# A change to a kernel

A Trainium2 kernel in raw Bass. Each change is traced through the code before it is run; then its result is given, and at the end why.

## The inputs

From the reference program:

~~~python
kernel_name = 'mk_prb_d4_jaxref_r8_0833a0'
~~~

The reference program's inputs, by name, type and shape:

~~~text
L0_attn_X: float32 [8, 256, 256]
L0_attn_Wq: float32 [256, 256]
L0_attn_bq: float32 [256]
L0_attn_Wk: float32 [256, 256]
L0_attn_bk: float32 [256]
L0_attn_Wv: float32 [256, 256]
L0_attn_bv: float32 [256]
L0_attn_Wo: float32 [256, 256]
L0_attn_bo: float32 [256]
L0_ffn_Wg: float32 [16, 256]
L0_ffn_W1: float32 [16, 176, 256]
L0_ffn_W3: float32 [16, 176, 256]
L0_ffn_W2: float32 [16, 256, 176]
L0_ffn_Ws1: float32 [352, 256]
L0_ffn_Ws3: float32 [352, 256]
L0_ffn_Ws2: float32 [256, 352]
L1_attn_Wq: float32 [256, 2048]
L1_attn_Wk: float32 [256, 512]
L1_attn_Wv: float32 [256, 512]
L1_attn_Wo: float32 [2048, 256]
L1_ffn_w_gate_up: float32 [2048, 256]
L1_ffn_w_down: float32 [256, 1024]
L2_attn_Wq: float32 [256, 256]
L2_attn_Wk: float32 [256, 256]
L2_attn_Wv: float32 [256, 256]
L2_attn_Wo: float32 [256, 256]
L2_attn_norm_w: float32 [256]
L2_ffn_norm_w: float32 [256]
L2_ffn_gate_w: float32 [32, 256]
L2_ffn_w13: float32 [32, 256, 256]
L2_ffn_w2: float32 [32, 128, 256]
L2_ffn_shared_gate_w: float32 [256, 128]
L2_ffn_shared_up_w: float32 [256, 128]
L2_ffn_shared_down_w: float32 [128, 256]
L3_attn_Wq: float32 [256, 256]
L3_attn_bq: float32 [256]
L3_attn_Wk: float32 [256, 256]
L3_attn_bk: float32 [256]
L3_attn_Wv: float32 [256, 256]
L3_attn_bv: float32 [256]
L3_attn_Wo: float32 [256, 256]
L3_attn_bo: float32 [256]
L3_ffn_router_w: float32 [64, 256]
L3_ffn_router_bias: float32 [64]
L3_ffn_gate_w: float32 [64, 64, 256]
L3_ffn_up_w: float32 [64, 64, 256]
L3_ffn_down_w: float32 [64, 256, 64]
L3_ffn_sh_gate_w: float32 [2, 256, 256]
L3_ffn_sh_up_w: float32 [2, 256, 256]
L3_ffn_sh_down_w: float32 [2, 256, 256]
~~~

## The kernel

This version passes the check below. Parts that the changes do not touch are left out, as marked.

~~~python
from contextlib import ExitStack
import numpy as np
import concourse.bass as bass
from concourse import mybir
STAGES = "0a,0f,1a,1f,2a,2f,3a,3f".split(",")
ALU = mybir.AluOpType
ACT = mybir.ActivationFunctionType
F32 = mybir.dt.float32
BF16 = mybir.dt.bfloat16
F32R = mybir.dt.float32r
I32 = mybir.dt.int32
AX_X = mybir.AxisListType.X
P = 128
D = 256
KD = D // P
SEQ = 256
NB = 8
TOK = NB * SEQ
NT = TOK // P
QT = SEQ // P
# ... lines 21 to 23 left out
SMALL = ("wq", "wk", "wv", "wo", "bq", "bk", "bv", "bo")
CONSTS = ("ident", "cmask", "cmask01", "before", "ones")
class Chain:
    def __init__(self, eng, sem, base=0):
        self.eng, self.sem, self.base, self.count = eng, sem, base, 0
# ... lines 29 to 32 left out
class Space:
    def __init__(self, nc, ctx, name):
        self.nc, self.ctx, self.name = nc, ctx, name
        self.sems = []
        ctx.callback(self.close)
    def sb(self, name, shape, dtype=F32):
        return self.ctx.enter_context(self.nc.sbuf_tensor(f"{self.name}_{name}", shape, dtype))
    def ps(self, name, shape, dtype=F32):
        return self.ctx.enter_context(self.nc.psum_tensor(f"{self.name}_{name}", shape, dtype))
    def sem(self, name):
        self.sems.append(self.nc.alloc_semaphore(name=f"{self.name}_{name}"))
        return self.sems[-1]
    def close(self):
# ... lines 46 to 55 stand in the diff
    with nc.Block() as block:
        @block.gpsimd
        def _(pool):
            nc.gpsimd.memset(zeros[:, :], 0.0).then_inc(zeroed, 1)
        @block.sync
        def _(sync):
# ... lines 62 to 67 stand in the diff
            for at in range(0, rows.shape[1], step):
                sync.dma_start(rows[:, at:at + step], zeros[:, :]).then_inc(cleared, 16)
def store(nc, out, const):
    with ExitStack() as ctx:
        store_all(nc, Space(nc, ctx, "store"), out, const)
# ... lines 73 to 79 left out
def normalize(nc, name, src, const, xn, xT, eps, rms, w_dram=None, add_src=False):
    with ExitStack() as ctx:
        sp = Space(nc, ctx, name)
# ... lines 83 to 97 left out
        w_in = sp.sem("w_in")
        chain = sp.sem("chain")
        ident = const["ident"]
        with nc.Block() as block:
# ... lines 102 to 144 left out
            def _(act):
                act.wait_ge(chain, 1)
                act.wait_ge(var_ready, 1)
                nc.scalar.activation(std[:, :], tmp[:, :], ACT.Sqrt, bias=epsb[:, 0:1]).then_inc(std_ready, 1)
                if w_dram is not None:
                    act.wait_ge(w_in, 16)
                for t in range(NT):
                    act.wait_ge(turned, t + 1)
                    if w_dram is None:
                        nc.scalar.activation(xT[:, :, t * P:(t + 1) * P], pT[t % 2][:, :, :],
                                             ACT.Copy).then_inc(copied, 1)
                    else:
                        for k in range(KD):
                            last = nc.scalar.activation(xT[:, k, t * P:(t + 1) * P], pT[t % 2][:, k, :],
                                                        ACT.Copy, scale=wcol[:, k:k + 1])
                        last.then_inc(copied, 1)
OOB = 65536.0
THR = 16
def dispatch_row(nc, xn, xg, n_rows, slot_d, t, j, dispatched):
    nc.gpsimd.indirect_dma_start(out=xg[:, :], out_offset=bass.IndirectOffsetOnAxis(ap=slot_d[:, t, j:j + 1], axis=0),
# ... lines 165 to 171 stand in the diff
        sp = Space(nc, ctx, name)
        w = sp.sb("w", [P, KD, E])
        bias = sp.sb("bias", [P, E])
# ... lines 175 to 204 left out
        w_in = sp.sem("w_in")
# ... lines 206 to 216 left out
        if blocks:
            passed = sp.sb("passed", [1, blocks[1], E])
            owner = sp.sb("owner", [1, blocks[1]])
        n_in = 4 + (bias_dram is not None)
        with nc.Block() as block:
            @block.sync
            def _(sync):
                sync.dma_start(w[:, :, :], w_dram).then_inc(w_in, 16)
                sync.dma_start(order[:, :], const["order_dram"][:, 0:E]).then_inc(w_in, 16)
                sync.dma_start(count_up[:, :], const["count_up_dram"]).then_inc(w_in, 16)
# ... lines 227 to 232 stand in the diff
            def _(pe):
                pe.wait_ge(w_in, 16 * n_in)
                for t in range(NT):
                    for k in range(KD):
                        last = nc.tensor.matmul(plog[t // per][:, t % per, :], xT[:, k, t * P:(t + 1) * P], w[:, k, :],
# ... lines 238 to 241 left out
                    nc.tensor.matmul(prank[i][:, :, :], const["before"][:, :], sel[:, i * per:(i + 1) * per, :],
                                     start=True, stop=True)
# ... lines 244 to 251 left out
            def _(dve):
# ... lines 253 to 266 left out
                def eight_best(to, of):
                    for t in range(NT):
                        nc.vector.max(to[:, t, :], of[:, t, :]).then_inc(chain, 1)
# ... lines 270 to 382 left out
def block_experts(nc, name, const, xn, wres, w_loaded, I, table, work, xg, y, slot, wt, K, wcol_dram=None,
                  y_out=None, rows_in=None):
    XR, YR, GR = 4, 4, 8
    parts = [(0, P)] if I == P else [(0, P), (P, I)]
# ... lines 387 to 393 left out
    with ExitStack() as ctx:
        sp = Space(nc, ctx, name)
# ... lines 396 to 423 left out
        def after(eng, sem, value):
            if value > 0:
                eng.wait_ge(sem, value)
        with nc.Block() as block:
# ... lines 428 to 455 left out
            def _(pe):
# ... lines 457 to 465 left out
                def turn_x(n):
                    after(pe, xT_ready, n - 1)
                    if work[n][0] == "routed":
                        r = turn[n]
                        pe.wait_ge(x_in[r % XR], 16 * (r // XR + 1))
                        rows = xs[r % XR][:, :]
                    else:
                        rows = xn[:, work[n][1], :]
# ... lines 474 to 513 left out
            def _(act):
                def copy_x(n):
# ... lines 516 to 519 left out
                    else:
                        for k in range(KD):
                            last = nc.scalar.activation(xgT[n % 2][:, k, :], pX[n % 2][:, k, :], ACT.Copy,
                                                        scale=wcol[:, k:k + 1])
# ... lines 524 to 581 left out
def gated_ffn(nc, name, const, xT, bank, n_pieces, cT=None, extra=None, combine=None):
# ... lines 583 to 588 left out
    with ExitStack() as ctx:
        sp = Space(nc, ctx, name)
# ... lines 591 to 613 left out
        w_in = [sp.sem(f"w_in{i}") for i in range(2)]
# ... lines 615 to 634 left out
        odd = n_pieces % 2
# ... lines 636 to 651 left out
        with nc.Block() as block:
            @block.sync
            def _(sync):
                def load(p, buf):
                    sync.dma_start(w[buf][:, :], bank[bass.ds(p, 1), :, :].rearrange("a p w -> p (a w)")
                                   ).then_inc(w_in[buf], 16)
                for half in range(2):
                    done = half * n_pieces
                    for buf in range(2):
                        if half:
                            sync.wait_ge(w_used, done - 1 + buf + (odd if buf == 0 else 0))
                        load(buf, buf)
                    if n_pieces // 2 > 1:
                        with sync.Fori(1, n_pieces // 2) as i:
                            for buf in range(2):
                                sync.wait_ge(w_used, 2 * i + (done + buf - 1))
                                load(2 * i + buf, buf)
                    if odd:
                        sync.wait_ge(w_used, done + n_pieces - 2)
                        load(n_pieces - 1, 0)
            @block.tensor
            def _(pe):
                def piece(half, p, buf, turn):
# ... lines 675 to 679 left out
                    def product(to, col, at, width):
                        parts = [(wp, xp, k) for k in range(KD) for wp, xp in ((wh, xh), (wh, xl), (wl, xh))]
# ... lines 682 to 758 left out
            if cT is not None:
                @block.gpsimd
                def _(pool):
                    def piece(half, p, buf, turn):
                        pool.wait_ge(w_in[buf], turn * 16 + 16 * (half * per_buf[buf] + 1))
                        pool.wait_ge(c_done, p * G + G * (half * n_pieces + 1 + (half and buf == 0 and odd)))
# ... lines 765 to 798 left out
            def _(dve):
# ... lines 800 to 830 left out
                for half in range(2):
                    def piece(p, buf, turn, more):
                        n = p + half * n_pieces
                        for g, (at, width) in enumerate(groups(half)):
# ... lines 835 to 840 left out
                            to = prod if cT is not None else hid[g]
# ... lines 842 to 864 left out
CAP = 32
# ... lines 866 to 869 left out
def slot_experts(nc, name, const, a, bank, xg, y, y_out, rows_in):
    NW, XR, YR = 4, 4, 4
    WB = KD * 2 * P + D
    S2 = 2 * CAP
    with ExitStack() as ctx:
        sp = Space(nc, ctx, name)
# ... lines 876 to 886 left out
        py = [sp.ps(f"py{i}", [P, 512]) for i in range(2)]
        pair_in = sp.sem("pair_in")
        w_in = [sp.sem(f"w_in{i}") for i in range(NW)]
# ... lines 890 to 901 left out
        def after(eng, sem, value):
            if value > 0:
                eng.wait_ge(sem, value)
        def cols(buf):
            return buf[:, 0:2 * S2].rearrange("p (j s) -> p j s", j=2)
        with nc.Block() as block:
# ... lines 908 to 926 left out
            def _(pe):
# ... lines 928 to 933 left out
                def hidden(q):
# ... lines 935 to 937 left out
                    for bank_of, at, done in ((pg, 0, g_done), (pu, P, u_done)):
# ... lines 939 to 944 left out
                        last.then_inc(done, 1)
# ... lines 946 to 997 left out
HS = 16
DH = D // HS
# ... lines 1000 to 1006 stand in the diff
    LEAD = 24
    ST = 3 * DH
# ... lines 1009 to 1018 stand in the diff
        v = sp.sb("v", [P, QT * KD, HC * VS])
        s = sp.sb("s", [P, RING, SC])
# ... lines 1021 to 1024 left out
        oT = [sp.sb(f"oT{i}", [P, KD, SEQ]) for i in range(2)]
        ring = [sp.ps(f"ring{i}", [P, 512]) for i in range(2)]
        ppT = [sp.ps(f"ppT{i}", [P, 512]) for i in range(2)]
# ... lines 1028 to 1034 stand in the diff
        hi_ready = sp.sem("hi_ready")
        lo_ready = sp.sem("lo_ready")
        hi_out = [sp.sem(f"hi_out{i}") for i in range(2)]
        lo_out = [sp.sem(f"lo_out{i}") for i in range(2)]
        stacked = [sp.sem(f"stacked{i}") for i in range(2)]
        v_done = sp.sem("v_done")
        v_ready = sp.sem("v_ready")
        s_done = sp.sem("s_done")
        max_ready = sp.sem("max_ready")
        exp_ready = sp.sem("exp_ready")
# ... lines 1045 to 1049 left out
        pv_done = sp.sem("pv_done")
        o_ready = sp.sem("o_ready")
        out_done = sp.sem("out_done")
# ... lines 1053 to 1065 stand in the diff
        SLOTS_ALL = range(-LEAD, NH + 4)
# ... lines 1067 to 1101 stand in the diff
                            sync.dma_start(to, of).then_inc(loaded, 16)
                    load(2 * c + 1, 0)
                    if c + 1 < NC:
# ... lines 1105 to 1113 stand in the diff
                    pool.wait_ge(inv_ready, H + 1)
                    for t, lo_, hi_ in spans:
                        rows = s[:, H % RING, lo_:hi_]
                        last = nc.gpsimd.tensor_tensor(rows, rows, rinv[:, H % RING, t:t + 1].broadcast_to([P, hi_ - lo_]),
                                                       ALU.mult)
                    last.then_inc(scaled, 1)
                    if H % 2:
                        send(H // 2)
            @block.tensor
            def _(pe):
# ... lines 1124 to 1135 stand in the diff
                    after(pe, hi_ready, sent["pieces"])
# ... lines 1137 to 1142 stand in the diff
                                                    wts["wv"][:, k, c * P:(c + 1) * P], start=(k == 0), stop=(k == KD - 1))
                    last.then_inc(v_done, 1)
                def scores(H):
# ... lines 1146 to 1157 stand in the diff
                        last = nc.tensor.transpose(ppT[H % 2][:, i * P:(i + 1) * P], s[:, H % RING, i * P:(i + 1) * P],
                                                   ident[:, :])
                    last.then_inc(turned, 1)
                def values(H):
                    b, h = divmod(H, HS)
                    c, j = divmod(h, HC)
                    pe.wait_ge(odd_copied if H % 2 else even_copied, H // 2 + 1)
                    if j == 0:
                        pe.wait_ge(v_ready, KD * b + c + 1)
                        after(pe, o_ready, b - 1)
                    first, final = j == 0, j == HC - 1
                    nc.tensor.matmul(pv[b % 2][:, c, :], v[:, c, j * P:(j + 1) * P], pT[H % 2][:, 0:SEQ],
                                     start=first, stop=final, skip_group_check=True)
                    last = nc.tensor.matmul(pv[b % 2][:, c, P:SEQ], v[:, KD + c, j * P:(j + 1) * P],
                                            pT[H % 2][:, SEQ:SC], start=False, stop=final, skip_group_check=True)
# ... lines 1173 to 1178 stand in the diff
                        for k in range(KD):
# ... lines 1180 to 1186 stand in the diff
                    i = piece_at(slot)
                    if i is not None:
                        piece(i)
                    if 0 <= slot < NH:
                        turn(slot)
                    for c in range(KD):
                        b = batch_at(slot - HC * c, 6)
                        if b is not None:
                            project_values(b, c)
                    b = batch_at(slot - HS - 2, 0)
                    if b is not None:
                        output(b)
                    if 0 <= slot - 1 < NH:
                        values(slot - 1)
            @block.scalar
            def _(act):
                def round_piece(i):
                    n, k = PIECES[i][1:]
# ... lines 1205 to 1211 stand in the diff
                    j = H % RING
                    for t, lo_, hi_ in spans:
                        last = nc.scalar.activation(s[:, j, lo_:hi_], s[:, j, lo_:hi_], ACT.Exp, scale=-1.0,
                                                    bias=nmax[:, j, t:t + 1], accum_out=rsum[:, j, t:t + 1])
                    last.then_inc(exp_ready, 1)
                def copy_p(H):
                    act.wait_ge(turned, H + 1)
                    nc.scalar.activation(pT[0][:, :], ppT[0][:, 0:SC], ACT.Copy).then_inc(even_copied, 1)
                def copy_o(b):
# ... lines 1221 to 1227 stand in the diff
                    i = piece_at(slot)
                    if i is not None:
                        round_piece(i)
                    if 0 <= slot < NH and slot % 2 == 0:
                        copy_p(slot)
                    b = batch_at(slot - HS, 0)
                    if b is not None:
                        copy_o(b)
            @block.vector
            def _(dve):
                def rest_piece(i):
# ... lines 1239 to 1245 stand in the diff
                    after(dve, pv_done, KD * (b - 1) + c + 1)
                    to = v[:, :, :].rearrange("p (t k) (j s) -> p t k j s", t=QT, j=HC)[:, :, c, :, 0:DH]
                    nc.vector.tensor_tensor(to, pj[:, 0:QT * P].rearrange("p (t j d) -> p t j d", t=QT, d=DH),
                                            bvb[:, c * P:(c + 1) * P].rearrange("p (j d) -> p j d", d=DH).unsqueeze(1)
                                            .broadcast_to([P, QT, HC, DH]), ALU.add).then_inc(v_ready, 1)
                def maxima(H):
# ... lines 1252 to 1254 left out
                    for t, lo_, hi_ in spans:
                        last = nc.vector.tensor_tensor_reduce(s[:, j, lo_:hi_], ring[H % 2][:, lo_:hi_],
                                                              const["cmask"][:, lo_:hi_], op0=ALU.add, scale=-scale,
# ... lines 1258 to 1262 left out
                def copy_p(H):
                    dve.wait_ge(turned, H + 1)
                    nc.vector.tensor_copy(pT[1][:, :], ppT[1][:, 0:SC]).then_inc(odd_copied, 1)
                def add_out(b):
                    dve.wait_ge(out_done, b + 1)
                    dve.wait_ge(bo_added, 1)
# ... lines 1269 to 1275 stand in the diff
                        inverse(slot + 2)
                    if 0 <= slot + 4 < NH:
                        maxima(slot + 4)
# ... lines 1279 to 1283 left out
                    for c in range(KD):
                        b = batch_at(slot - HC * c, 6)
                        if b is not None:
                            copy_values(b, c)
                    b = batch_at(slot - HS - 3, 0)
                    if b is not None:
                        add_out(b)
HL = 2
EL = D // HL
def linear_attention(nc, name, const, xT, w, o, resident, send):
    with ExitStack() as ctx:
        sp = Space(nc, ctx, name)
        wts = {n: sp.sb(n, [P, KD, D]) for n in ("wq", "wk", "wv")}
        cm = sp.sb("cm", [P, SC])
        xb = sp.sb("xb", [P, KD, SEQ])
        v = sp.sb("v", [P, QT, D])
        q = sp.sb("q", [P, HL, SEQ])
        k = sp.sb("k", [P, HL, SEQ])
        f = sp.sb("f", [P, HL, SEQ])
        a = sp.sb("a", [P, HL, SEQ])
# ... lines 1304 to 1315 left out
        w_in = sp.sem("w_in")
# ... lines 1317 to 1320 left out
        v_ready = sp.sem("v_ready")
# ... lines 1322 to 1331 left out
        tiles = [(h, t) for h in range(HL) for t in range(QT)]
        with nc.Block() as block:
            @block.sync
            def _(sync):
                for n in ("wq", "wk", "wv"):
                    sync.dma_start(wts[n][:, :, :], w[n]).then_inc(w_in, 16)
                sync.dma_start(cm[:, :], const["cmask01T_dram"]).then_inc(w_in, 16)
                for to, of, loaded in resident:
                    sync.dma_start(to, of).then_inc(loaded, 16)
            @block.gpsimd
            def _(pool):
                for b in range(NB):
                    pool.wait_ge(v_done, b + 1)
                    nc.gpsimd.tensor_copy(xb[:, :, :], xT[:, :, b * SEQ:(b + 1) * SEQ]).then_inc(xb_ready, 1)
# ... lines 1346 to 1348 left out
            def _(pe):
                def project_batch(b, first=False):
# ... lines 1351 to 1353 left out
                    for to, n, done in ((pk, "wk", k_done), (pq, "wq", q_done)):
# ... lines 1355 to 1360 left out
                        last.then_inc(done, 1)
                    if not first:
                        pe.wait_ge(v_ready, b)
                    for t in range(QT):
                        for c in range(KD):
                            last = nc.tensor.matmul(pv[:, t, :], xb[:, c, t * P:(t + 1) * P], wts["wv"][:, c, :],
                                                    start=(c == 0), stop=(c == KD - 1))
                    last.then_inc(v_done, 1)
                def attend(b):
# ... lines 1370 to 1376 left out
                    pe.wait_ge(v_ready, b + 1)
# ... lines 1378 to 1394 left out
            def _(act):
                with act.Fori(0, NB) as b:
# ... lines 1397 to 1407 left out
                    nc.scalar.activation(v[:, :, :], pv[:, :, :], ACT.Copy).then_inc(v_ready, 1)
                    act.wait_ge(chain, b * NCHAIN + 6)
                    for h, t in tiles:
                        nc.scalar.activation(up[:, h, t * P:(t + 1) * P], a[:, h, t * P:(t + 1) * P], ACT.Exp,
                                             bias=nmid[:, h, t:t + 1])
                        last = nc.scalar.activation(down[:, h, t * P:(t + 1) * P], a[:, h, t * P:(t + 1) * P], ACT.Exp,
                                                    bias=a[:, h, t * P + P // 2 - 1:t * P + P // 2], scale=-1.0)
# ... lines 1415 to 1452 left out
def project(nc, name, const, xT, w_dram):
    with ExitStack() as ctx:
        sp = Space(nc, ctx, name)
        w = sp.sb("w", [P, KD, D])
        po = [sp.ps(f"po{i}", [P, 2, D]) for i in range(4)]
        w_in = sp.sem("w_in")
        done = sp.sem("done")
        added = sp.sem("added")
        with nc.Block() as block:
# ... lines 1462 to 1465 left out
            def _(pe):
                pe.wait_ge(w_in, 16)
                for i in range(NT // 2):
# ... lines 1469 to 1474 left out
                    last.then_inc(done, 1)
            @block.vector
            def _(dve):
                for i in range(NT // 2):
                    dve.wait_ge(done, i + 1)
                    nc.vector.tensor_tensor(const["x"][:, 2 * i:2 * i + 2, :], const["x"][:, 2 * i:2 * i + 2, :],
                                            po[i % 4][:, :, :], ALU.add).then_inc(added, 1)
HQ = 16
HKV = 4
GQ = HQ // HKV
HB = GQ + 1
EH = 128
NBLK = 2 * HB * QT
NTT = NBLK // 4
def attention_mixed(nc, name, const, xT, w):
    scale = float(EH) ** -0.5
# ... lines 1491 to 1493 left out
    with ExitStack() as ctx:
        sp = Space(nc, ctx, name)
        wq = sp.sb("wq", [P, KD, HKV, GQ * EH])
        wk = sp.sb("wk", [P, KD, HKV * EH])
        wv = sp.sb("wv", [P, KD, HKV * EH])
        wo = sp.sb("wo", [P, HQ, D])
# ... lines 1500 to 1530 left out
        ppT = sp.ps("ppT", [P, 512])
        pout = sp.ps("pout", [P, QT, D])
        w_in = sp.sem("w_in")
# ... lines 1534 to 1539 left out
        v_ready = sp.sem("v_ready")
# ... lines 1541 to 1567 left out
        def after(eng, sem, value):
            if value > 0:
                eng.wait_ge(sem, value)
# ... lines 1571 to 1577 left out
        with nc.Block() as block:
            @block.sync
            def _(sync):
                sync.dma_start(wk[:, :, :], w["wk"]).then_inc(w_in, 16)
                sync.dma_start(wv[:, :, :], w["wv"]).then_inc(w_in, 16)
                sync.dma_start(wq[:, :, :, :], w["wq"]).then_inc(w_in, 16)
                for to, n in ((cos, "cos"), (sin, "sin"), (decay, "decay"), (wo, "wo")):
                    sync.dma_start(to[:, :, :], w[n]).then_inc(w_in, 16)
# ... lines 1586 to 1605 left out
            def _(pe):
                sent = {"keys": 0, "decays": 0, "values": 0}
# ... lines 1608 to 1642 left out
                def turn(n, m):
# ... lines 1644 to 1651 left out
                    for c in range(4):
                        blk = 4 * m + c
                        kind, h, t = blk // (HB * QT), blk // QT % HB, blk % QT
                        last = nc.tensor.transpose(pt[:, c * P:(c + 1) * P], src[:, kind, t, h, :], ident[:, :])
                    last.then_inc(tt_done, 1)
                def scores(H):
# ... lines 1658 to 1660 left out
                    of = tt[n % 2]
                    for kind, bank, read, done in ((0, pS, max_ready, s_done), (1, pG, g_read, g_done)):
                        after(pe, read, H)
                        nc.tensor.matmul(bank[:, 0:P], of[:, kind, h, 0, :], of[:, kind, GQ, 0, :], start=True, stop=True)
                        nc.tensor.matmul(bank[:, P:SC], of[:, kind, h, 1, :], of[:, kind, GQ, :, :],
                                         start=True, stop=True).then_inc(done, 1)
# ... lines 1667 to 1672 left out
                def values(H):
                    of = v[H // GQ % 4]
                    pe.wait_ge(pT_read, H + 1)
                    pe.wait_ge(v_ready, H // GQ + 1)
# ... lines 1677 to 1723 left out
            def _(act):
                def split(bank):
                    return bank[:, :].rearrange("p (h e) -> p h e", e=EH)
                def gates(b, t):
# ... lines 1728 to 1732 left out
                    if t == QT - 1:
                        act.wait_ge(k_read, QT * (b + 1))
                        nc.scalar.activation(gate[:, :, :, :], gate[:, :, :, :], ACT.Ln, bias=1.0).then_inc(gate_ready, 1)
                def decay_exps(b, t):
# ... lines 1737 to 1740 left out
                    nc.scalar.activation(down[b % 2][:, t, :, :], split(pkd), ACT.Exp, scale=-1.0).then_inc(decay_ready, 1)
# ... lines 1742 to 1759 left out
                def copy_values(n):
                    act.wait_ge(v_done, n + 1)
                    after(act, oT_done, GQ * (n - 3))
                    nc.scalar.activation(v[n % 4][:, :, :], pv, ACT.Copy).then_inc(v_ready, 1)
# ... lines 1764 to 1768 left out
                def exps(H):
                    act.wait_ge(max_ready, H + 1)
                    j = H % GQ
                    for t, (lo, hi) in enumerate(spans):
                        last = nc.scalar.activation(s[j][:, lo:hi], s[j][:, lo:hi], ACT.Exp, scale=-1.0,
                                                    bias=nmax[j][:, t:t + 1], accum_out=rsum[j][:, t:t + 1])
                    last.then_inc(exp_ready, 1)
                def copy_p(H):
                    act.wait_ge(pT_done, H + 1)
                    after(act, oT_done, H - 1)
                    nc.scalar.activation(pT[H % 2][:, :], ppT[:, 0:SC], ACT.Copy).then_inc(pT_read, 1)
                def copy_o(H):
                    act.wait_ge(oT_done, H + 1)
                    nc.scalar.activation(oT[H % 2][:, :], po[:, :], ACT.Copy, scale=0.5).then_inc(oT_read, 1)
# ... lines 1783 to 1887 left out
def program(nc, a, out):
    with ExitStack() as ctx:
        sp = Space(nc, ctx, "all")
        const = {"x": sp.sb("x", [P, NT, D])}
# ... lines 1892 to 1895 left out
        const["order_dram"] = a["order"]
        const["count_up_dram"] = a["count_up"]
        const["blocks_of_dram"] = a["blocks_of"]
# ... lines 1899 to 1905 stand in the diff
                    kept.sem("dispatched"), [kept.sem(f"y_out{i}") for i in range(4)])
        def sender(n_rows, slot_d, dispatched):
            return lambda i: dispatch_row(nc, xn, xg, n_rows, slot_d, i // 4, i % 4, dispatched)
        ALL_SENT = 16 * NT * 4
        with ExitStack() as layer:
            E, I, NBLK = 16, 176, 80
            kept = Space(nc, layer, "l0")
# ... lines 1913 to 1931 stand in the diff
                              wt, 4, y_out=y_out, rows_in=(dispatched, ALL_SENT))
            gated_ffn(nc, "f0", const, xT, a["L0_shared"], 3,
                      combine=(y[0:NBLK * P, :], slot, wt, 4, [(sem, 16 * NBLK // 4) for sem in y_out]))
        if "1a" in STAGES or "1f" in STAGES:
            normalize(nc, "n1", const["x"], const, xn, xT, 1e-5, False)
        if "1a" in STAGES:
            attention_mixed(nc, "a1", const, xT, {k: a["L1_" + k] for k in ("wq", "wk", "wv", "wo", "cos", "sin", "decay")})
        if "1f" in STAGES:
            gated_ffn(nc, "f1", const, xT, a["L1_bank"], 8)
        if "2a" in STAGES or "2f" in STAGES:
            normalize(nc, "n2", const["x"], const, xn, xT, 1e-5, False)
        with ExitStack() as layer:
            E, NBLK = 32, 96
            kept = Space(nc, layer, "l2")
            table = kept.sb("table", [1, NBLK], I32)
            slot_d, slot, wt, dispatched, y_out = slots(kept)
            w_loaded = kept.sem("w_loaded")
            o = kept.sb("o", [P, NT, D])
            fT = o[:, :, :].rearrange("p t d -> p (t d)").rearrange("p (k c) -> p k c", k=KD)
            normalize(nc, "n2f", xn, const, xn, fT, 1e-6, True, a["L2_ffn_norm"], add_src=True)
            route_slots(nc, "r2", const, fT, a["L2_gate"], E, 4, slot_d, slot, wt, cap=2 * TOK * 4 // E,
                        blocks=(table, NBLK))
            wres = kept.sb("wres", [P, E + 1, 6 * P])
            resident = [(wres[:, e:e + 11, :], a["L2_resident"][:, e:e + 11, :], w_loaded) for e in range(0, E + 1, 11)]
            linear_attention(nc, "a2", const, xT, {k: a["L2_" + k] for k in ("wq", "wk", "wv")}, o, resident,
                             sender(NBLK * P, slot_d, dispatched))
            normalize(nc, "n2o", o, const, o, xT, 1e-6, True, a["L2_attn_norm"])
            project(nc, "p2", const, xT, a["L2_wo"])
            work = [("shared", t, E) for t in range(NT // 2)] + [("routed", b) for b in range(NBLK)] + \
                [("shared", t, E) for t in range(NT // 2, NT)]
            block_experts(nc, "e2", const, xn, wres, [(w_loaded, 16 * len(resident))], P, table, work, xg, y, slot, wt, 4,
                          a["L2_ffn_norm"], rows_in=(dispatched, ALL_SENT))
        if "3a" in STAGES or "3f" in STAGES:
            normalize(nc, "n3", const["x"], const, xn, xT, 1e-5, False)
# ... lines 1966 to 1974 stand in the diff
                      combine=(y[0:NSLOT, :], slot, wt, 4, [(sem, 16 * SCH // 4) for sem in y_out]))
        store(nc, out, const)
def host_layout(inp):
    f = {k: np.asarray(v) for k, v in inp.items()}
    a = {"X": f["L0_attn_X"]}
    def bank(w1, w3, w2, expert_of):
        rows = w1.shape[0]
        n = -(-rows // P)
        E = int(expert_of.max()) + 1
        b = np.zeros((n, P, KD * 2 * P + D + P), np.float32)
        for p in range(n):
            r = slice(p * P, min((p + 1) * P, rows))
# ... lines 1987 to 1991 left out
            for part in range(PARTS if E > 1 else 0):
                b[p, :, KD * 2 * P + D:][part * E + expert_of[r], np.arange(m)] = 1.0
# ... lines 1994 to 1996 left out
    a["L1_bank"] = bank(gu[:n], gu[n:], f["L1_ffn_w_down"].T, np.zeros(n, np.int64))
# ... lines 1998 to 2001 left out
    for l in ("L0_", "L3_"):
# ... lines 2003 to 2010 left out
    E, I = f["L0_ffn_W1"].shape[:2]
    sh = f["L0_ffn_Ws1"].shape[0]
    a["L0_shared"] = bank(f["L0_ffn_Ws1"], f["L0_ffn_Ws3"], f["L0_ffn_Ws2"].T, np.zeros(sh, np.int64))
    def rows(w):
# ... lines 2015 to 2024 left out
    E, I = f["L2_ffn_w2"].shape[:2]
    w13 = f["L2_ffn_w13"].transpose(0, 2, 1)
    def resident(w1, w3, w2):
        n, I = w1.shape[:2]
        gu = np.concatenate([w1.transpose(0, 2, 1), w3.transpose(0, 2, 1)], 2)
        gu = gu.reshape(n, KD, P, 2 * I).transpose(2, 0, 1, 3).reshape(P, n, KD * 2 * I)
        parts = -(-I // P)
# ... lines 2032 to 2041 left out
    E, I = f["L3_ffn_gate_w"].shape[:2]
# ... lines 2043 to 2077 left out
~~~

## The check

Each version is built for the chip and then run in the instruction-level simulator with its race detector on. The run must end, and the outputs must be finite and agree with the reference within bounds. A version can fail by a data race, a semaphore race, a deadlock, NaN or inf, wrong values, a read of memory that it has not written, or a refusal by the build. The simulator fills memory that was never written with NaN and refuses most reads of bytes that still belong to an earlier tile.

## Change 1, to the kernel above

~~~diff
--- before.py
+++ after.py
@@ -46,10 +46,10 @@
         if self.sems:
             self.nc.clear_and_free_semaphores(self.sems)
             self.nc.all_engine_barrier()
-def setup(nc, x_dram, const, blank):
+def setup(nc, x_dram, const, blank, prefetch):
     with ExitStack() as ctx:
-        load_all(nc, Space(nc, ctx, "setup"), x_dram, const, blank)
-def load_all(nc, sp, x_dram, const, blank):
+        load_all(nc, Space(nc, ctx, "setup"), x_dram, const, blank, prefetch)
+def load_all(nc, sp, x_dram, const, blank, prefetch):
     loaded = sp.sem("loaded")
     zeroed = sp.sem("zeroed")
     rows, zeros, cleared = blank
@@ -62,6 +62,8 @@
             sync.dma_start(const["x"][:, :, :], x_dram.rearrange("b (s p) d -> p (b s) d", p=P)).then_inc(loaded, 16)
             for name in CONSTS:
                 sync.dma_start(const[name][:, :], const[name + "_dram"]).then_inc(loaded, 16)
+            for to, of, done in prefetch:
+                sync.dma_start(to, of).then_inc(done, 16)
             sync.wait_ge(loaded, 16 * (1 + len(CONSTS)))
             sync.wait_ge(zeroed, 1)
             step = zeros.shape[1]
@@ -165,7 +167,7 @@
                                  in_=xn[:, t, :], in_offset=None, bounds_check=n_rows - 1,
                                  oob_is_err=False).then_inc(dispatched, 16)
 def route_slots(nc, name, const, xT, w_dram, E, K, slot_d, slot, wt, groups=None, bias_dram=None,
-                renorm=True, cap=None, fixed=None, blocks=None, cleared=None):
+                renorm=True, cap=None, fixed=None, blocks=None, cleared=None, prefetch=()):
     per = min(NT, 512 // E)
     banks = NT // per
     with ExitStack() as ctx:
@@ -227,6 +229,8 @@
                 sync.dma_start(blocks_of[:, :], const["blocks_of_dram"]).then_inc(w_in, 16)
                 if bias_dram is not None:
                     sync.dma_start(bias[:, :], bias_dram[0, :].partition_broadcast(P)).then_inc(w_in, 16)
+                for to, of, loaded in prefetch:
+                    sync.dma_start(to, of).then_inc(loaded, 16)
                 if cleared:
                     sync.wait_ge(*cleared)
             @block.tensor
@@ -1000,7 +1004,23 @@
 HC = P // DH
 SC = P + SEQ
 VS = P + DH
-def attention_small(nc, name, const, xT, w, scale, qk_rows, send, resident=()):
+def small_weights(kept, w):
+    tiles = {n: kept.sb(n, [P, KD, D]) for n in ("wq", "wk", "wv", "wo")}
+    tiles |= {n: kept.sb(n, [P, KD]) for n in ("bq", "bk")}
+    tiles |= {n: kept.sb(n, [P, D]) for n in ("bv", "bo")}
+    loads = []
+    for loaded, names in ((kept.sem("qk_in"), ("wq", "bq", "wk", "bk")), (kept.sem("v_in"), ("wv", "bv")),
+                          (kept.sem("o_in"), ("wo", "bo"))):
+        for n in names:
+            if n in ("bv", "bo"):
+                loads.append((tiles[n][:, :], w[n][0, :].partition_broadcast(P), loaded))
+            elif n in ("bq", "bk"):
+                loads.append((tiles[n][:, :], w[n], loaded))
+            else:
+                loads.append((tiles[n][:, :, :], w[n], loaded))
+        tiles[names[0] + "_in"] = (loaded, 16 * len(names))
+    return tiles, loads
+def attention_small(nc, name, const, xT, wts, scale, qk_rows, send, resident=()):
     NH = NB * HS
     CHUNK = 2 * SEQ
     NC = TOK // CHUNK
@@ -1009,10 +1029,8 @@
     RING = 8
     with ExitStack() as ctx:
         sp = Space(nc, ctx, name)
-        wts = {n: sp.sb(n, [P, KD, D]) for n in ("wq", "wk", "wv", "wo")}
-        bias = [sp.sb(f"bias{i}", [P, KD]) for i in range(2)]
-        bvb = sp.sb("bvb", [P, D])
-        bob = sp.sb("bob", [P, D])
+        bias = [wts["bq"], wts["bk"]]
+        bvb, bob = wts["bv"], wts["bo"]
         hi = [sp.sb(f"hi{i}", [P, CHUNK], F32R) for i in range(2)]
         lo = [sp.sb(f"lo{i}", [P, CHUNK], F32R) for i in range(2)]
         stack = [[sp.sb(f"{n}s{i}", [P, HC // 2, SEQ], F32R) for i in range(2)] for n in "qk"]
@@ -1028,7 +1046,6 @@
         pv = [sp.ps(f"pv{i}", [P, KD, SEQ]) for i in range(2)]
         pj = sp.ps("pj", [P, 512])
         pend = sp.ps("pend", [P, QT, D])
-        w_in = sp.sem("w_in")
         v_zeroed = sp.sem("v_zeroed")
         bo_added = sp.sem("bo_added")
         piece_done = sp.sem("piece_done")
@@ -1053,13 +1070,16 @@
         added = sp.sem("added")
         ident = const["ident"]
         spans = ((0, 0, P), (1, P, SC))
-        PIECES = [(c, n, k) for c in range(NC) for n in range(2) for k in range(KD)]
+        first_banks = [ppT[0][:, :], ppT[1][:, :], pend[:, :, :].rearrange("p t d -> p (t d)")]
+        PIECES = [(c, n, k) for c in range(NC) for k in range(KD) for n in range(2)]
         def after(eng, sem, value):
             if value > 0:
                 eng.wait_ge(sem, value)
         def piece_at(slot):
             c, left = divmod(slot + LEAD, 2 * HS)
             return 4 * c + left // 3 if left % 3 == 0 and left < 12 and 0 <= c < NC else None
+        def piece_bank(i):
+            return first_banks[i] if i < len(first_banks) else pj[:, :]
         def batch_at(slot, ahead):
             b, left = divmod(slot + ahead, HS)
             return b if left == 0 and 0 <= b < NB else None
@@ -1067,35 +1087,32 @@
         with nc.Block() as block:
             @block.sync
             def _(sync):
-                for n in ("wq", "wk", "wv", "wo"):
-                    sync.dma_start(wts[n][:, :, :], w[n]).then_inc(w_in, 16)
-                for to, n in ((bias[0], "bq"), (bias[1], "bk")):
-                    sync.dma_start(to[:, :], w[n]).then_inc(w_in, 16)
-                for to, n in ((bvb, "bv"), (bob, "bo")):
-                    sync.dma_start(to[:, :], w[n][0, :].partition_broadcast(P)).then_inc(w_in, 16)
                 def store(i):
                     c, n, k = PIECES[i]
-                    for part, ready, tiles, out in ((0, hi_ready, hi, hi_out), (1, lo_ready, lo, lo_out)):
+                    heads = slice(HC * k, HC * (k + 1))
+                    for ready, tiles, out, parts in ((hi_ready, hi, hi_out, ((0, 2), (0, 1))[n]),
+                                                     (lo_ready, lo, lo_out, ((1,), (2,))[n])):
                         sync.wait_ge(ready, i + 1)
-                        sync.dma_start(qk_rows[n, part, k * P:(k + 1) * P, c * CHUNK:(c + 1) * CHUNK],
-                                       tiles[i % 2][:, :].bitcast(F32)).then_inc(out[i % 2], 16)
+                        for part in parts:
+                            sync.dma_start(qk_rows[n, heads, part, :, c * CHUNK:(c + 1) * CHUNK],
+                                           tiles[i % 2][:, :].bitcast(F32)).then_inc(out[i % 2], 16)
                 def load(b, half):
                     c = b // 2
                     for i in range(2):
-                        sync.wait_ge(hi_out[i], 16 * 2 * (c + 1))
-                        sync.wait_ge(lo_out[i], 16 * 2 * (c + 1))
+                        sync.wait_ge(hi_out[i], 16 * 2 * (2 * c + half + 1))
+                        sync.wait_ge(lo_out[i], 16 * (2 * c + half + 1))
                     after(sync, s_done, HS * b + HC * (half - 1))
-                    for n, parts in ((0, (0, 1, 0)), (1, (0, 0, 1))):
+                    for n in range(2):
                         for odd in range(2):
-                            for j, part in enumerate(parts):
-                                rows = qk_rows[n, part, half * P:(half + 1) * P, b * SEQ:(b + 1) * SEQ].rearrange(
-                                    "(a o d) t -> o d a t", o=2, d=DH)[odd]
-                                at = 64 * odd + DH * j
-                                sync.dma_start(stack[n][half][at:at + DH, :, :].bitcast(F32), rows).then_inc(stacked[half], 16)
-                for i in range(4):
-                    store(i)
+                            rows = qk_rows[n, HC * half + odd:HC * (half + 1):2, :, :, b * SEQ:(b + 1) * SEQ]
+                            sync.dma_start(stack[n][half][64 * odd:64 * odd + ST, :, :].bitcast(F32),
+                                           rows.rearrange("a j d t -> (j d) a t")).then_inc(stacked[half], 16)
+                store(0)
+                store(1)
+                load(0, 0)
+                store(2)
+                store(3)
                 for c in range(NC):
-                    load(2 * c, 0)
                     load(2 * c, 1)
                     if c == 0:
                         for to, of, loaded in resident:
@@ -1105,9 +1122,11 @@
                         for i in range(4 * c + 4, 4 * c + 8):
                             store(i)
                     load(2 * c + 1, 1)
+                    if c + 1 < NC:
+                        load(2 * c + 2, 0)
             @block.gpsimd
             def _(pool):
-                pool.wait_ge(w_in, 16 * 8)
+                pool.wait_ge(*wts["wo_in"])
                 nc.gpsimd.tensor_tensor(const["x"][:, :, :], const["x"][:, :, :],
                                         bob[:, :].unsqueeze(1).broadcast_to([P, NT, D]), ALU.add).then_inc(bo_added, 1)
                 for H in range(NH):
@@ -1124,12 +1143,13 @@
                 sent = {"pieces": 0, "values": 0}
                 def piece(i):
                     c, n, k_out = PIECES[i]
-                    after(pe, hi_ready, i)
-                    after(pe, lo_ready, i)
-                    after(pe, v_ready, sent["values"])
+                    if i > len(first_banks):
+                        after(pe, hi_ready, i)
+                        after(pe, lo_ready, i)
+                        after(pe, v_ready, sent["values"])
                     sent["pieces"] = i + 1
                     for k in range(KD):
-                        last = nc.tensor.matmul(pj[:, :], wts[("wq", "wk")[n]][:, k, k_out * P:(k_out + 1) * P],
+                        last = nc.tensor.matmul(piece_bank(i), wts[("wq", "wk")[n]][:, k, k_out * P:(k_out + 1) * P],
                                                 xT[:, k, c * CHUNK:(c + 1) * CHUNK], start=(k == 0), stop=(k == KD - 1))
                     last.then_inc(piece_done, 1)
                 def project_values(b, c):
@@ -1137,6 +1157,8 @@
                     after(pe, lo_ready, sent["pieces"])
                     after(pe, v_ready, KD * b + c)
                     sent["values"] = KD * b + c + 1
+                    if b == 0 and c == 0:
+                        pe.wait_ge(*wts["wv_in"])
                     for t in range(QT):
                         for k in range(KD):
                             last = nc.tensor.matmul(pj[:, t * P:(t + 1) * P], xT[:, k, b * SEQ + t * P:b * SEQ + (t + 1) * P],
@@ -1146,12 +1168,15 @@
                     b, h = divmod(H, HS)
                     half, a, r = h // HC, h % HC // 2, 64 * (h % 2)
                     if h % HC == 0:
-                        pe.wait_ge(stacked[half], 16 * 12 * (b + 1))
+                        pe.wait_ge(stacked[half], 16 * 4 * (b + 1))
                     after(pe, max_ready, H - 1)
                     q, k = (stack[n][half][r:r + ST, a, :] for n in range(2))
                     nc.tensor.matmul(ring[H % 2][:, 0:P], q[:, 0:P], k[:, 0:P], start=True, stop=True)
                     nc.tensor.matmul(ring[H % 2][:, P:SC], q[:, P:SEQ], k[:, :], start=True, stop=True).then_inc(s_done, 1)
                 def turn(H):
+                    if H == 0:
+                        pe.wait_ge(hi_ready, len(first_banks))
+                        pe.wait_ge(lo_ready, len(first_banks))
                     pe.wait_ge(scaled, H + 1)
                     after(pe, odd_copied if H % 2 else even_copied, H // 2)
                     for i in range(3):
@@ -1173,6 +1198,8 @@
                     if final:
                         last.then_inc(pv_done, 1)
                 def output(b):
+                    if b == 0:
+                        pe.wait_ge(*wts["wo_in"])
                     pe.wait_ge(o_ready, b + 1)
                     after(pe, added, b)
                     for t in range(QT):
@@ -1180,7 +1207,7 @@
                             last = nc.tensor.matmul(pend[:, t, :], oT[b % 2][:, k, t * P:(t + 1) * P], wts["wo"][:, k, :],
                                                     start=(k == 0), stop=(k == KD - 1))
                     last.then_inc(out_done, 1)
-                pe.wait_ge(w_in, 16 * 8)
+                pe.wait_ge(*wts["wq_in"])
                 for slot in SLOTS_ALL:
                     if 0 <= slot + 4 < NH:
                         scores(slot + 4)
@@ -1205,7 +1232,7 @@
                     act.wait_ge(piece_done, i + 1)
                     after(act, hi_out[i % 2], 16 * (i // 2))
                     after(act, lo_ready, i - 1)
-                    nc.scalar.activation(hi[i % 2][:, :], pj[:, :], ACT.Identity,
+                    nc.scalar.activation(hi[i % 2][:, :], piece_bank(i), ACT.Identity,
                                          bias=bias[n][:, k:k + 1]).then_inc(hi_ready, 1)
                 def exps(H):
                     act.wait_ge(max_ready, H + 1)
@@ -1221,7 +1248,7 @@
                     act.wait_ge(pv_done, KD * (b + 1))
                     after(act, out_done, b - 1)
                     nc.scalar.activation(oT[b % 2][:, :, :], pv[b % 2][:, :, :], ACT.Copy).then_inc(o_ready, 1)
-                act.wait_ge(w_in, 16 * 8)
+                act.wait_ge(*wts["wq_in"])
                 for slot in SLOTS_ALL:
                     if 0 <= slot + 3 < NH:
                         exps(slot + 3)
@@ -1239,7 +1266,7 @@
                     n, k = PIECES[i][1:]
                     dve.wait_ge(hi_ready, i + 1)
                     after(dve, lo_out[i % 2], 16 * (i // 2))
-                    nc.vector.scalar_tensor_tensor(out=lo[i % 2][:, :], in0=pj[:, :], scalar=bias[n][:, k:k + 1],
+                    nc.vector.scalar_tensor_tensor(out=lo[i % 2][:, :], in0=piece_bank(i), scalar=bias[n][:, k:k + 1],
                                                    in1=hi[i % 2][:, :], op0=ALU.add, op1=ALU.subtract).then_inc(lo_ready, 1)
                 def copy_values(b, c):
                     dve.wait_ge(v_done, KD * b + c + 1)
@@ -1269,7 +1296,8 @@
                     nc.vector.tensor_tensor(const["x"][:, 2 * b:2 * b + QT, :], const["x"][:, 2 * b:2 * b + QT, :],
                                             pend[:, :, :], ALU.add).then_inc(added, 1)
                 nc.vector.memset(v[:, :, :], 0.0).then_inc(v_zeroed, 1)
-                dve.wait_ge(w_in, 16 * 8)
+                dve.wait_ge(*wts["wq_in"])
+                dve.wait_ge(*wts["wv_in"])
                 dve.wait_ge(v_zeroed, 1)
                 for slot in SLOTS_ALL:
                     if 0 <= slot + 2 < NH:
@@ -1899,7 +1927,7 @@
         xn = sp.sb("xn", [P, NT, D])
         xT = sp.sb("xT", [P, KD, TOK])
         xg = nc.dram_tensor("xg", (96 * P, D), F32, kind="Internal").ap()
-        qk_rows = nc.dram_tensor("qk_rows", (2, 2, D, TOK), F32, kind="Internal").ap()
+        qk_rows = nc.dram_tensor("qk_rows", (2, HS, 3, DH, TOK), F32, kind="Internal").ap()
         y = nc.dram_tensor("y", (96 * P, D), F32, kind="Internal").ap()
         def slots(kept):
             return (kept.sb("slot_d", [P, NT, 4], I32), kept.sb("slot", [P, NT, 4], I32), kept.sb("wt", [P, NT, 4]),
@@ -1913,19 +1941,20 @@
             slot_d, slot, wt, dispatched, y_out = slots(kept)
             table = kept.sb("table", [1, NBLK], I32)
             w_loaded = kept.sem("w_loaded")
+            wts, w_loads = small_weights(kept, {k: a["L0_" + k] for k in SMALL})
             with ExitStack() as first:
                 sp0 = Space(nc, first, "blank")
                 zeros = sp0.sb("zeros", [P, 6144])
                 cleared = sp0.sem("cleared")
                 rows = xg.rearrange("(p r) d -> p (r d)", p=P)
-                setup(nc, a["X"], const, (rows, zeros, cleared))
+                setup(nc, a["X"], const, (rows, zeros, cleared), w_loads)
                 normalize(nc, "n0", const["x"], const, xn, xT, 1e-5, False)
                 route_slots(nc, "r0", const, xT, a["L0_Wg"], E, 4, slot_d, slot, wt, groups=(4, 2), renorm=False,
                             blocks=(table, NBLK), cleared=(cleared, 16 * (rows.shape[1] // zeros.shape[1])))
             with ExitStack() as experts:
                 wres = Space(nc, experts, "l0e").sb("wres", [P, E, 2 * KD * I + 2 * D])
                 resident = [(wres[:, e:e + 4, :], a["L0_resident"][:, e:e + 4, :], w_loaded) for e in range(0, E, 4)]
-                attention_small(nc, "a0", const, xT, {k: a["L0_" + k] for k in SMALL}, 0.25, qk_rows,
+                attention_small(nc, "a0", const, xT, wts, 0.25, qk_rows,
                                 sender(NBLK * P, slot_d, dispatched), resident)
                 work = [("routed", b) for b in range(NBLK)]
                 block_experts(nc, "e0", const, xn, wres, [(w_loaded, 16 * len(resident))], I, table, work, xg, y, slot,
@@ -1966,9 +1995,10 @@
         with ExitStack() as layer:
             kept = Space(nc, layer, "l3")
             slot_d, slot, wt, dispatched, y_out = slots(kept)
+            wts, w_loads = small_weights(kept, {k: a["L3_" + k] for k in SMALL})
             route_slots(nc, "r3", const, xT, a["L3_router"], SEX, 4, slot_d, slot, wt, bias_dram=a["L3_router_bias"],
-                        cap=CAP, fixed=CAP)
-            attention_small(nc, "a3", const, xT, {k: a["L3_" + k] for k in SMALL}, 0.25, qk_rows,
+                        cap=CAP, fixed=CAP, prefetch=w_loads)
+            attention_small(nc, "a3", const, xT, wts, 0.25, qk_rows,
                             sender(NSLOT, slot_d, dispatched))
             slot_experts(nc, "s3", const, a, a["L3_bank"], xg, y, y_out, rows_in=(dispatched, ALL_SENT))
             gated_ffn(nc, "f3", const, xT, a["L3_shared"], 4,
~~~

### Trace

1. Hunks in order.
- `setup`/`load_all`: new `prefetch`; `sync.dma_start(to, of).then_inc(done, 16)` on the sync queue.
- `route_slots`: the same kind of loop after `bias_dram`.
- `small_weights`: tiles wq, wk, wv, wo, bq, bk, bv, bo and semaphores qk_in, v_in, o_in, all in `kept`.
- `attention_small`: takes `wts`; loses `w_in`; gains `first_banks` (ppT[0], ppT[1], pend) and `piece_bank`; PIECES goes from (c, n, k) to (c, k, n).
- sync: `store` writes three copies into a new `qk_rows` layout; `load` has new counts and two DMAs per tensor; issue order altered.
- gpsimd, PE, ACT, DVE: waits moved to `*_in`; `stacked` count 12 becomes 4; `turn(0)` waits for three pieces; ACT and DVE read `piece_bank(i)`.
- `program`: `qk_rows` becomes (2, HS, 3, DH, TOK); the two callers pass `wts`.

2. Weight loads. qk_in is raised by wq, bq, wk, bk: 4 × 16 = 64, and `tiles[names[0] + "_in"] = (loaded, 16 * len(names))` gives wq_in = (qk_in, 64). v_in and o_in each reach 32 from two DMAs. PE, ACT and DVE wait for wq_in before the slots; PE and DVE wait for wv_in, PE at b == 0, c == 0; gpsimd and `output(0)` wait for wo_in. Every reader of wq, wk, bq and bk is behind 64, of wv and bv behind 32, of wo behind 32. `bob` is read only by gpsimd, `bvb` only by DVE. All waits are full totals, so no partial count is involved.

3. PSUM of the first pieces. Pieces fall at left = 0, 3, 6, 9, slots -24, -21, -18, -15. Piece 0 goes to ppT[0], 1 to ppT[1], 2 to pend, 3 to pj. `if i > len(first_banks)` skips the wait for i = 0..3; each of those has a bank not used before in this block. Piece 4 goes to pj again and waits hi_ready 4 and lo_ready 4, so piece 3 has been read. `project_values(0, 0)` at slot -6 waits for `sent["pieces"]` = 4. ppT[0] is next written by `turn(0)`, which waits hi_ready 3 and lo_ready 3. pend is next written by `output(0)`, later in PE's order than that wait. Widths are 512 fp32, one bank each. ACT reads a bank for hi, then DVE waits `hi_ready, i + 1` before reading it. These accesses are ordered.

4. `qk_rows` contents. i = 4c + 2k + n, so i % 2 = n: hi[0] always holds q, hi[1] k. For q, hi goes to parts 0 and 2, lo to 1; for k, hi goes to 0 and 1, lo to 2. The old stacks were q (hi, lo, hi), k (hi, hi, lo): the same. `rows` for half 0, odd 1 is heads 1, 3, 5, 7, and "(j d) a t" gives [48, 4, 256], matching `stack[n][half][64:112]`. The old row order inside the 48 was 16·j + d, also unchanged. Part writes are [8, 16, 512] against a [128, 512] tile: the element counts agree at 65,536, and whether the builder accepts differing shapes is not printed.

5. `load` counts. Each piece now raises hi_out[n] by 2 × 16 = 32 and lo_out[n] by 16. load(0, 0) comes after store(0) and store(1): hi_out[i] ≥ 16·2·1 = 32, lo_out ≥ 16; both equal what was issued. load(0, 1) needs 64 and 32, after store(2) and store(3). stacked[half] gets 2 × 2 DMAs, 64 per batch, matching `16 * 4 * (b + 1)`. Stack reuse: load(1, 0) waits s_done 16 - 8 = 8, the last read of half 0 by batch 0. These agree.

6. Does hi_out have other readers whose counts were scaled with it? ACT's `round_piece` keeps `after(act, hi_out[i % 2], 16 * (i // 2))`, a context line. Before, one DMA per piece made 16·(i//2) mean "every earlier store of this tile has ended". Now a piece gives 32.
- i = 0, 1: value 0, no wait.
- i = 2: waits hi_out[0] ≥ 16. store(0) issued part 0 and part 2, both from hi[0], both +16 on hi_out[0], back to back with no wait between.
- i = 4: waits 32, where 64 would be needed to cover store(2).
- i = 15: waits hi_out[1] ≥ 112, where 224 are due.

DVE's `after(dve, lo_out[i % 2], 16 * (i // 2))` remains right, as lo is stored once.

7. Could something else order piece 2's write after both DMAs of store(0)? ACT's other waits are `piece_done` ≥ 3 and `lo_ready` ≥ 1. Piece 2 on PE goes into pend with no wait (step 3), so piece_done 3 follows no store. lo_ready 1 is DVE's, raised from hi_ready 1, with no DMA behind it. The sync engine's wait in load(0, 0) for 32 orders only the sync queue; ACT waits on nothing raised after it. Nothing closes the gap.

8. What 16 shows. The Trainium skill's DMA page states that two DMAs in flight on one semaphore can fill the count between them, and that completion is not FIFO per issuing engine. So ≥ 16 at i = 2 can be met by the part 0 store, the part 2 store, or a mixture. The wait is ambiguous; behind it `nc.scalar.activation(hi[i % 2][:, :], ...)` overwrites hi[0] while the other DMA may still read it. PE has little else between slots -24 and -18, so ACT will actually be standing at this wait while the two stores run. The ambiguous wait comes first, the unordered write one instruction later. The same fault spreads: load(2c + 2, 0) waits 32·(2c + 3) while store(4c + 4) and store(4c + 6) are no longer kept apart by ACT's wait.

9. Space. The weights (8 KiB + 2 KiB of biases and a few bytes) now live through routing and the expert block. The other tiles are partly unprinted, so the total cannot be formed.

10. Weighing. The undoubled count in `round_piece` is present on every schedule, first at piece 2 of layer 0's attention. It is a semaphore wait that either of two concurrent DMAs can satisfy, with a data race on hi[0] as its consequence. The wait precedes the write, so a semaphore race is the likelier first report, with a data race close behind. A build refusal over the store's shapes or over space is possible but not shown by the printed lines.

Verdict before the run: it fails with a semaphore race (chance of passing: 4 in 100).

### Result

The version failed with a semaphore race.

~~~text
SemaphoreRace: Activation (I-3040) waits for semaphore $114 a0_hi_out0 >= 16, which can be met by SP (I-545) (incremented it to 16) and also by SP (I-546) (incremented it to 32): on hardware the wait may pass after either.
~~~

## Trying a fix

Step 6 of the trace found this: `store(0)` raises `a0_hi_out0` to 16 and then to 32 (SP I-545 and I-546), while Activation I-3040 is the wait of `round_piece(2)`, still at 16. The count has to be 32 per earlier piece of the same tile.

~~~diff
--- before.py
+++ after.py
@@ -1231,5 +1231,5 @@
                     n, k = PIECES[i][1:]
                     act.wait_ge(piece_done, i + 1)
-                    after(act, hi_out[i % 2], 16 * (i // 2))
+                    after(act, hi_out[i % 2], 16 * 2 * (i // 2))
                     after(act, lo_ready, i - 1)
                     nc.scalar.activation(hi[i % 2][:, :], piece_bank(i), ACT.Identity,
~~~

The wait now counts both copies of every earlier store of that tile, so piece 2 waits for 32 and piece 15 for 224. This also orders `store(4c + 6)` after the 32·(2c + 3) that `load(2c + 2, 0)` counts. `lo_out` keeps one copy per piece. No deadlock appears, since `store(i - 2)` needs only earlier work. A later fault in the left-out lines remains possible. Chance of passing: 88 in 100.

The patched version passed the check.

The run confirms the recounted wait: no race, no deadlock, and values within bounds in the simulator; the patched version was not run on a chip. The patch cures the fault. It gives up only the overlap of rewriting a `hi` tile with the second copy out of it, which was the fault itself. Both copies, the early banks and the prefetch stay. The printed code shows no other place to mend.

## Why change 1 failed

For a wait for at least a count, an increment that it does not count is safe when it is ordered after the wait, or after the increments that the wait counts. The two copies of `store(0)` each add 16 and are ordered in neither way, so the message names both as able to meet the wait for 16. In the passing kernel one copy per piece made 16 per earlier piece the full count, and `store(i)` for a later piece of the same tile came only after the wait.

A chip could be harmed too. The DMA page says that two DMAs in flight on one semaphore can fill the count between them, so ACT could rewrite `hi[0]` while a copy still reads it.

The trace in hindsight. The forecast was right. Step 6 decided it, and its counts recount correctly. Step 7 is right that no other wait closes the gap.

Two phrases slip: in step 7 `lo_ready` 1 does have the weight loads behind it, though no store, and in step 8 the write is not one instruction after the `hi_out` wait, since the `lo_ready` wait stands between them.

Step 8's claim that ACT stands at the wait while the copies run is a timing guess; the ambiguity does not need it. The patched version leaves the store's shapes and the tiles alone and builds, which settles the doubts of steps 4 and 9. The second fault, the unordered write of `hi[0]`, follows from the short wait; the patched version lacks it, since ACT now waits for both copies.

To carry over. When a change makes one step issue two DMAs on a semaphore where it issued one, recount every wait on that semaphore, including waits on other engines that the diff leaves as context.
